# Sharing part of the edge-row gather with per-row DMAs issued from the SP and ACT queues

A Trainium2 kernel in raw Bass, reviewed for correctness before it was run.

## The reference

~~~python
import numpy as np
import jax
import jax.numpy as jnp
def _softmax(x, axis=-1):
    return jax.nn.softmax(x, axis=axis)
def _gelu(x):
    return jax.nn.gelu(x, approximate=True)
def _silu(x):
    return jax.nn.silu(x)
def _sigmoid(x):
    return jax.nn.sigmoid(x)
def _layernorm(x, axis=-1, eps=1e-05):
    m = jnp.mean(x, axis=axis, keepdims=True)
    v = jnp.var(x, axis=axis, keepdims=True)
    return (x - m) / jnp.sqrt(v + eps)
def _scatter_add(tgt, idx, src, axis=0):
    return tgt.at[idx].add(src)
def _segment_sum(src, seg, n):
    return jax.ops.segment_sum(src, seg, n)
kernel_name = 'mk_gnn_preln_d1_gnn_r8_ac0864'
def setup_inputs(seed: int=0):
    np.random.seed(seed)
    _w = jnp.asarray
    def _rec_inputs():
        import jax
        import jax.numpy as jnp
        _gk = jax.random.key(seed)
        x = -0.0005121 + 1.001 * jax.random.normal(jax.random.fold_in(_gk, 1), (12500, 64), jnp.float32)
        src = jax.random.randint(jax.random.fold_in(_gk, 2), (200000,), 0, 12500, jnp.int32)
        dst = jnp.minimum((12500 * jax.random.uniform(jax.random.fold_in(_gk, 3), (200000,)) ** 2.0).astype(jnp.int32), 99999)
        _o = jnp.argsort(dst, stable=True)
        src = src[_o]
        dst = dst[_o]
        return (x, src, dst)
    x, src, dst = _rec_inputs()
    def _L0_gnn_setup():
        import jax, jax.numpy as jnp
        import numpy as np
        N_NODES = 6250
        N_EDGES = 100000
        D_FEAT = 64
        D_HID = 128
        key = jax.random.key(seed)
        k_hid, k_w1, k_w2, k_src, k_dst = jax.random.split(key, 5)
        hid = jax.random.normal(k_hid, (N_NODES, D_FEAT), dtype=jnp.float32)
        W1 = jax.random.normal(k_w1, (2 * D_FEAT, D_HID), dtype=jnp.float32) * (1.0 / np.sqrt(2 * D_FEAT))
        b1 = jnp.zeros((D_HID,), dtype=jnp.float32)
        W2 = jax.random.normal(k_w2, (D_HID, D_FEAT), dtype=jnp.float32) * (1.0 / np.sqrt(D_HID))
        b2 = jnp.zeros((D_FEAT,), dtype=jnp.float32)
        src_idx = jax.random.randint(k_src, (N_EDGES,), 0, N_NODES, dtype=jnp.int64 if jax.config.jax_enable_x64 else jnp.int32)
        dst_idx = jax.random.randint(k_dst, (N_EDGES,), 0, N_NODES, dtype=jnp.int64 if jax.config.jax_enable_x64 else jnp.int32)
        return {'hid': hid, 'W1': W1, 'b1': b1, 'W2': W2, 'b2': b2, 'src_idx': src_idx, 'dst_idx': dst_idx}
    _L0_gnn_all = _L0_gnn_setup()
    _L0_gnn_in = {k: v for k, v in _L0_gnn_all.items() if k in ('W1', 'b1', 'W2', 'b2')}
    del _L0_gnn_all
    return {'x': x, 'src': src, 'dst': dst, 'L0_gnn_W1': _L0_gnn_in['W1'], 'L0_gnn_b1': _L0_gnn_in['b1'], 'L0_gnn_W2': _L0_gnn_in['W2'], 'L0_gnn_b2': _L0_gnn_in['b2']}
def reference(x, src, dst, L0_gnn_W1, L0_gnn_b1, L0_gnn_W2, L0_gnn_b2):
    import jax
    import jax.numpy as jnp
    def _L0_gnn_ref(hid, W1, b1, W2, b2, src_idx, dst_idx):
        import jax, jax.numpy as jnp
        import numpy as np
        N_NODES = 6250
        N_EDGES = 100000
        D_FEAT = 64
        D_HID = 128
        n_nodes = hid.shape[0]
        e = jnp.concatenate([hid[src_idx], hid[dst_idx]], axis=1)
        m = jax.nn.relu(e @ W1 + b1) @ W2 + b2
        s = jax.ops.segment_sum(m, dst_idx, num_segments=n_nodes)
        cnt = jax.ops.segment_sum(jnp.ones((m.shape[0],), dtype=m.dtype), dst_idx, num_segments=n_nodes)
        return s / jnp.maximum(cnt, 1.0)[:, None]
    h = jnp.maximum(_layernorm(x, axis=-1), 0.0)
    x = x + _L0_gnn_ref(h, L0_gnn_W1, L0_gnn_b1, L0_gnn_W2, L0_gnn_b2, src, dst)
    return x
_drawn_inputs = setup_inputs
def setup_inputs(seed=0):
    import zlib
    import numpy as np
    out = dict(_drawn_inputs(seed))
    spreads = {'L0_gnn_b1': (0.0, 0.1), 'L0_gnn_b2': (0.0, 0.1)}
    factors = {}
    for name, (base, spread) in spreads.items():
        noise = np.random.default_rng([zlib.crc32(name.encode()), seed]).standard_normal(out[name].shape)
        drawn = base * np.exp(spread * noise) if base else spread * noise
        out[name] = jnp.asarray(drawn.astype(out[name].dtype))
    for name, factor in factors.items():
        out[name] = (out[name] * factor).astype(out[name].dtype)
    return out
~~~

## The kernel before

This version passed the check below.

Parts that the change does not touch are left out, as marked.

~~~python
from contextlib import ExitStack
import concourse.bass as bass
from concourse import mybir
F32 = mybir.dt.float32
BF16 = mybir.dt.bfloat16
I32 = mybir.dt.int32
ALU = mybir.AluOpType
ACT = mybir.ActivationFunctionType
AX = mybir.AxisListType
NODES, FEAT, HID, EDGES = 12500, 64, 128, 200000
EPS = 1e-5
NP = 125
NT = NODES // NP
PAIRS = NT // 2
SPLIT = 112
UNIT = 4
UNITS = -(-PAIRS // UNIT)
LOADS = (0, 1, 3, 6, 9, UNITS)
STAGES, HS = 4, 2
WIN = 128
QE = 512
QUADS = -(-EDGES // QE)
FULL = EDGES // QE
REST = EDGES - FULL * QE
CHUNKS = -(-EDGES // 128)
QT = -(-QUADS // 128)
RAW, RAW_A = 10, 6
RAW_AFTER = {3: 1, 4: 3, 5: 5, 6: 7, 7: 9, 8: 11, 9: 12}
RING = 36
WINDOWS = 8
MEMBERS = 4
FAR = 255.0
PAD = 65535
MOST = NODES // WIN + 2
ACOLS = 12800
BT = 4
BATCHES = NT // BT
LATE = 4
RISE = NODES / (EDGES / QE) ** 2
def last_quad(b):
    if b == BATCHES - 1:
        return QUADS - 1
    n = 0
    while RISE * max(n + 1 - LATE, 0) ** 2 < BT * NP * (b + 1) + 1:
        n += 1
    return n
MEAN_AT = [min(last_quad(b) + 3, QUADS + 2) for b in range(BATCHES)]
STORES = (0, 4, 8, 12, 16, 20, 23, 24, BATCHES)
def gnn_kernel(nc, x, src, dst, W1, b1, W2, b2, out):
    p_table = nc.dram_tensor("p_table", [NODES, HID], F32).ap()
    q_table = nc.dram_tensor("q_table", [NODES + WIN, HID], F32).ap()
    ctx = ExitStack()
    with ctx:
        def sb(name, shape, dt=F32):
            return ctx.enter_context(nc.sbuf_tensor(name, shape, dt))
        def sem(name):
            return ctx.enter_context(nc.semaphore(name))
        def sems(names):
            return [sem(n) for n in names.split()]
        ident = sb("ident", [128, 128])
        ident16 = sb("ident16", [128, 128], BF16)
        ones16 = sb("ones16", [128, 1], BF16)
        columns = sb("columns", [128, WIN])
        rows_f = sb("rows_f", [128, 1])
        eps = sb("eps", [128, 1])
        zeros = sb("zeros", [128, 128])
        w1 = sb("w1", [128, 2, 2, HID])
        b1_all = sb("b1_all", [NP, HID])
        w2 = sb("w2", [HID, FEAT])
        fold = sb("fold", [FEAT + 1, FEAT + 1])
        xs = sb("xs", [NP, NT, FEAT])
        stats = sb("stats", [NP, NT, 6])
        raw_stats = sb("raw_stats", [128, 4 * RAW, 6])
        two, diff, var, rstd, shift_n = (sb(n, [NP, NT]) for n in ("two", "diff", "var", "rstd", "shift_n"))
        r_two, r_diff, r_var, r_rstd, r_shift = (
            sb(n, [128, 4 * RAW]) for n in ("r_two", "r_diff", "r_var", "r_rstd", "r_shift"))
        hs = sb("hs", [NP, HS, 2 * UNIT, FEAT])
        most, inverse = sb("most", [NP, 2, BT]), sb("inverse", [NP, 2, BT])
        acc = sb("acc", [128, ACOLS])
        sums = acc[0:FEAT + 1, :]
        sums_u = sb("sums_u", [HID, 2, WIN])
        NE = QT * QE
        ZERO_DVE, ZERO_ACT = (2 * NE, 2 * NE + 3800), (2 * NE + 3800, 2 * NE + 6600)
        src_f, dst_f = (acc[:, k * NE:(k + 1) * NE].rearrange("p (t e) -> p t e", t=QT) for k in range(2))
        src_i, dst_i = (acc[:, k * NE:(k + 1) * NE].bitcast(I32).rearrange("p (t e) -> p t e", t=QT) for k in range(2))
        low = sb("low", [128, QT])
        high = sb("high", [128, QT])
        span = sb("span", [128, QT])
        limit = sb("limit", [128, QT])
        early = sb("early", [128, QT])
        worst = sb("worst", [128, QT])
        real = sb("real", [128, QE])
        worst_i = real[0:1, :].bitcast(I32)
        widest = sb("widest", [1, 1], I32)
        shift = sb("shift", [128, MOST])
        base = sb("base", [128, QT * 128])
        base_i = sb("base_i", [1, QT * 128], I32)
        idx_raw = sb("idx_raw", [128, 4 * RAW], I32)
        src_e = sb("src_e", [128, QT * 512], I32)
        rel_e = sb("rel_e", [128, QT * 512])
        rel_q = sb("rel_q", [128, QT, QE], BF16)
        g = sb("g", [128, RING, 4 * HID])
        slots = g[:, :, :].rearrange("p k c -> p (k c)")
        P_AT, UNIT_COLS = RAW * 512, 2 * UNIT * HID
        HT_AT = RING * 512 - PAIRS * NP
        RAW_AT = HT_AT - 4 * RAW * FEAT
        HT_SLOT, RAW_SLOT = HT_AT // 512, RAW_AT // 512
        p_stage = [slots[0:NP, P_AT + k * UNIT_COLS:P_AT + (k + 1) * UNIT_COLS] for k in range(STAGES)]
        ht = slots[:, HT_AT:HT_AT + PAIRS * NP].rearrange("p (b n) -> p b n", n=NP)
        raw_h = slots[:, RAW_AT:RAW_AT + 4 * RAW * FEAT].rearrange("p (j f) -> p j f", f=FEAT)
        raw_t = sb("raw_t", [128, 2, 2, 128])
        spans_i = raw_t[0:1, :, :, :].rearrange("o n k e -> o (n k e)").bitcast(I32)
        work = sb("work", [128, STAGES * UNIT_COLS])
        q_stage = [work[0:NP, k * UNIT_COLS:(k + 1) * UNIT_COLS] for k in range(STAGES)]
# ... lines 115 to 118 left out
        bank = [ctx.enter_context(nc.psum_tensor(f"bank{i}", [128, 512], F32)) for i in range(8)]
# ... lines 120 to 126 left out
        w_in, b1_in, w2_in, b2_in, idx_in, src_in, dst_in, q_pad = sems(
            "w_in b1_in w2_in b2_in idx_in src_in dst_in q_pad")
        x_in = [sem(f"x_in{n}") for n in range(len(LOADS) - 1)]
        stats_done, two_done, diff_done, var_done, sq_done, m2_done, std_done, rstd_done, shift_done = sems(
            "stats_done two_done diff_done var_done sq_done m2_done std_done rstd_done shift_done")
        h_done, ht_psum, ht_done, p_psum, q_psum, p_staged, q_staged = sems(
            "h_done ht_psum ht_done p_psum q_psum p_staged q_staged")
        p_out, q_out = ([sem(f"{table}_out{k}") for k in range(STAGES)] for table in "pq")
        raw_in = sems("raw_in_a raw_in_b")
        raw_h_done, raw_psum, raw_turned, raw_p_psum, raw_p_done = sems(
            "raw_h_done raw_psum raw_turned raw_p_psum raw_p_done")
        src_cast, src_psum, src_table, dst_cast, dst_psum, dst_table, row_table = sems(
            "src_cast src_psum src_table dst_cast dst_psum dst_table row_table")
        low_done, high_done, real_done, span_done, limit_done, early_done, worst_done, base_psum, base_done, windows, \
            span_psum, span_done_i, worst_done_i, widest_done = sems(
                "low_done high_done real_done span_done limit_done early_done worst_done base_psum base_done windows "
                "span_psum span_done_i worst_done_i widest_done")
        v_zero, columns_done = sems("v_zero columns_done")
        gathered = [sem(f"gathered{k}") for k in range(RING)]
        window_in = [sem(f"window_in{k}") for k in range(WINDOWS)]
        row_done, spread_done, zq_done, z_done, r_done, u_psum, u_copied, v_psum, v_done = sems(
            "row_done spread_done zq_done z_done r_done u_psum u_copied v_psum v_done")
        o_psum, most_done, inverse_done, mean_done, out_done = sems("o_psum most_done inverse_done mean_done out_done")
        windows_shifted, windows_counted, rows_in, rows_used, w_loaded, m_made, m_turned, m_spread, q_spread, z_made, \
            r_made, u_made, u_moved, v_made, item_done, all_added = sems(
                "windows_shifted windows_counted rows_in rows_used w_loaded m_made m_turned m_spread q_spread z_made "
                "r_made u_made u_moved v_made item_done all_added")
        block = ctx.enter_context(nc.Block())
        x_v = x.rearrange("(b p j) f -> p b (j f)", p=NP, j=2)
        out_v = out.rearrange("(b p j) f -> p b (j f)", p=NP, j=2)
        p_v = p_table.rearrange("(b p j) h -> p b (j h)", p=NP, j=2)
        q_v = q_table[0:NODES, :].rearrange("(b p j) h -> p b (j h)", p=NP, j=2)
        def pairs(tiles):
            return tiles.rearrange("p (b j) f -> p b (j f)", j=2)
        def columns_of(table, t):
            return table[:, 512 * t:512 * (t + 1)].rearrange("e (q c) -> e c q", c=4)
        def tile_of(b):
            return b[:, :].rearrange("e (c q) -> e c q", c=4)
        def edges_of(table, t):
            if t == 0:
                return table[:, t, :].rearrange("q (e c) -> q c e", c=4)
            return table[:, t, :].rearrange("q (c e) -> q c e", c=4)
        def chunks_of(n):
            return CHUNKS - 4 * n if n == QUADS - 1 else 4
        def unit_pairs(u):
            return min(UNIT, PAIRS - UNIT * u)
        def banks_of(u):
            return -(-unit_pairs(u) // 2)
        def banks_to(u):
            return sum(banks_of(k) for k in range(u))
        def all_out(k):
            return 32 * len(range(k, UNITS, STAGES))
        def slot(n):
            return n % RING
        def rows_landed(n):
            return 64 * (n // RING - (slot(n) < RAW)) + 16 * chunks_of(n)
        def first_nodes(eng, n):
            _, nodes = nc.values_load_multi_w_load_instructions(
                base_i[0:1, n:min(n + 8, QUADS)], engines=[eng.engine], min_val=0, max_val=NODES - 1,
                skip_runtime_bounds_check_because="dst holds nodes")
            return nodes
        def if_one_window(eng, fast, general):
            eng.wait_ge(widest_done, 1)
            most_nodes = eng.value_load(widest[0:1, 0:1], min_val=0, max_val=NODES + WIN)
            with eng.If(most_nodes < WIN):
                fast()
            with eng.Else():
                general()
        def window_start(eng, low_n, j):
            return nc.s_assert_within(eng.snap(low_n + j * WIN), 0, NODES - 1, skip_runtime_bounds_check_because=
                                      "the quad's windows start at or below its largest dst")
        def first_rows_in(eng):
            eng.wait_ge(raw_p_done, RAW)
            for k in range(RAW, RING):
                eng.wait_ge(gathered[k], 64)
        def items(eng, per_quad, per_window, after=None):
            count_items = eng.alloc_register("items")
            eng.reg_mov(count_items, 1)
            eng.wait_ge(windows_counted, 1)
            with eng.Fori(0, QUADS) as n:
                if per_quad:
# ... lines 208 to 216 left out
        def _(sp):
            def load_edges(what, to, loaded):
                at = (QT - 1) * 128 * QE
                rows = FULL - (QT - 1) * 128
                sp.dma_start(to[:, 0:QT - 1, :],
                             what[0:at].rearrange("(t p e) -> p t e", p=128, e=QE)).then_inc(loaded, 16)
                sp.dma_start(to[0:rows, QT - 1, :],
                             what[at:at + rows * QE].rearrange("(p e) -> p e", e=QE)).then_inc(loaded, 16)
                sp.dma_start(to[rows:rows + 1, QT - 1, 0:REST],
                             what[FULL * QE:EDGES].rearrange("(p e) -> p e", p=1)).then_inc(loaded, 16)
            sp.dma_start(idx_raw[:, :].rearrange("p (n c) -> p n c", c=4),
                         src[0:RAW * QE].rearrange("(n p c) -> p n c", p=128, c=4)).then_inc(idx_in, 16)
            for n, (u, to) in enumerate(zip(LOADS, LOADS[1:])):
                b = slice(UNIT * u, min(UNIT * to, PAIRS))
                tiles = pairs(xs[:, 2 * b.start:2 * b.stop, :])
                sp.dma_start(tiles[0:SPLIT], x_v[0:SPLIT, b, :]).then_inc(x_in[n], 16)
                sp.dma_start(tiles[SPLIT:NP], x_v[SPLIT:NP, b, :]).then_inc(x_in[n], 16)
            sp.wait_ge(pads, 1)
            load_edges(src, src_i, src_in)
            def store_units(table, stage, staged, stored):
                for u in range(UNITS):
                    b = slice(UNIT * u, UNIT * u + unit_pairs(u))
                    rows = stage[u % STAGES].rearrange("p (b h) -> p b h", h=2 * HID)[:, 0:unit_pairs(u), :]
                    sp.wait_ge(staged, banks_to(u + 1))
                    sp.dma_start(table[0:SPLIT, b, :], rows[0:SPLIT]).then_inc(stored[u % STAGES], 16)
                    sp.dma_start(table[SPLIT:NP, b, :], rows[SPLIT:NP]).then_inc(stored[u % STAGES], 16)
            store_units(p_v, p_stage, p_staged, p_out)
            sp.wait_ge(pads, 2)
            load_edges(dst, dst_i, dst_in)
            sp.wait_ge(zeroed, 1)
            sp.dma_start(q_table[NODES:NODES + WIN, :], zeros[0:WIN, :]).then_inc(q_pad, 16)
            store_units(q_v, q_stage, q_staged, q_out)
            for k in range(STAGES):
                sp.wait_ge(q_out[k], all_out(k))
            sp.wait_ge(q_pad, 16)
            sp.wait_ge(windows, 1)
            def store_means(k):
                b, to = STORES[k], STORES[k + 1]
                tiles, s = pairs(xs[:, BT * b:BT * to, :]), slice(BT * b // 2, BT * to // 2)
                sp.wait_ge(mean_done, to)
                sp.dma_start(out_v[0:SPLIT, s, :], tiles[0:SPLIT]).then_inc(out_done, 16)
                sp.dma_start(out_v[SPLIT:NP, s, :], tiles[SPLIT:NP]).then_inc(out_done, 16)
            def fast():
                stores = 0
                for n in range(QUADS):
                    k = n % WINDOWS
                    if n >= WINDOWS:
                        sp.wait_ge(zq_done, n - WINDOWS + 1)
                    if n % 8 == 0:
                        firsts = first_nodes(sp, n)
                    sp.dma_start(qw[:, k, :], q_table[bass.ds(firsts[n % 8], WIN), :]).then_inc(window_in[k], 16)
                    if n == MEAN_AT[STORES[stores + 1] - 1] + WINDOWS + 3:
                        store_means(stores)
                        stores += 1
                while stores < len(STORES) - 1:
                    store_means(stores)
                    stores += 1
            def general():
                def load_general(n, j, m):
                    low_n = sp.value_load(base_i[0:1, bass.ds(n, 1)], min_val=0, max_val=NODES - 1)
                    at = window_start(sp, low_n, j)
                    sp.wait_ge(item_done, m)
                    sp.dma_start(qw[:, 0, :], q_table[bass.ds(at, WIN), :]).then_inc(w_loaded, 16)
                items(sp, None, load_general)
                for k in range(len(STORES) - 1):
                    store_means(k)
            if_one_window(sp, fast, general)
            sp.wait_ge(out_done, 32 * (len(STORES) - 1))
        @block.gpsimd
        def _(pool):
            nc.gpsimd.memset(ident[:, :], 0.0).then_inc(idents, 1)
            pool.wait_ge(idents, 1)
            nc.gpsimd.affine_select(out=ident[:, :], in_=ident[:, :], compare_op=ALU.not_equal, fill=1.0,
                                    base=0, pattern=[[-1, 128]], channel_multiplier=1).then_inc(idents, 1)
            nc.gpsimd.iota(columns[:, :], pattern=[[1, WIN]], base=0, channel_multiplier=0,
                           allow_small_or_imprecise_dtypes=True).then_inc(consts, 1)
            nc.gpsimd.iota(rows_f[:, :], pattern=[[0, 1]], base=0, channel_multiplier=1,
                           allow_small_or_imprecise_dtypes=True).then_inc(consts, 1)
            nc.gpsimd.iota(shift[:, :], pattern=[[WIN, MOST]], base=0, channel_multiplier=0,
                           allow_small_or_imprecise_dtypes=True).then_inc(consts, 1)
            pool.wait_ge(idx_in, 16)
            for n in range(RAW):
                if n in RAW_AFTER:
                    pool.wait_ge(ht_done, RAW_AFTER[n])
                for j in range(4 * n, 4 * n + 4):
                    nc.gpsimd.indirect_dma_start(
                        out=raw_h[:, j, :], out_offset=None, in_=x,
                        in_offset=bass.IndirectOffsetOnAxis(ap=idx_raw[:, j:j + 1], axis=0)).then_inc(raw_in[n >= RAW_A], 16)
            for k in range(STAGES):
                pool.wait_ge(p_out[k], all_out(k))
            def gather(n):
                if n == RAW or n % 128 == 0:
                    pool.wait_ge(src_table, n // 128 + 1)
                if n == RAW_SLOT:
                    pool.wait_ge(raw_psum, RAW)
                if n == HT_SLOT:
                    pool.wait_ge(q_psum, UNITS)
                if n >= RING:
                    pool.wait_ge(u_psum, n - RING + 1)
                for j in range(chunks_of(n)):
                    nc.gpsimd.indirect_dma_start(
                        out=g[:, slot(n), j * HID:(j + 1) * HID], out_offset=None, in_=p_table,
                        in_offset=bass.IndirectOffsetOnAxis(ap=src_e[:, 4 * n + j:4 * n + j + 1], axis=0))\
                        .then_inc(gathered[slot(n)], 16)
            def fast():
                for n in range(RING, QUADS):
                    gather(n)
            def general():
                first_rows_in(pool)
                pool.wait_ge(src_table, QT)
                for n in range(QUADS):
                    pool.wait_ge(rows_used, n + 1)
                    for j in range(4):
                        nc.gpsimd.indirect_dma_start(
                            out=g[:, 0, j * HID:(j + 1) * HID], out_offset=None, in_=p_table,
                            in_offset=bass.IndirectOffsetOnAxis(ap=src_e[:, 4 * n + j:4 * n + j + 1], axis=0))\
                            .then_inc(rows_in, 16)
            for n in range(RAW, RING):
# ... lines 335 to 337 left out
        def _(act):
            nc.scalar.preload_act_table(ACT.Sqrt)
            act.wait_ge(w1_zero, 1)
            for half in (0, 1):
                act.dma_start(w1[FEAT * half:FEAT * (half + 1), half, :, :],
                              W1.rearrange("(a f) h -> f a h", a=2)).then_inc(w_in, 16)
            act.dma_start(b1_all[:, :], b1.rearrange("(o h) -> o h", o=1).to_broadcast([NP, HID])).then_inc(b1_in, 16)
            act.dma_start(w2[:, :], W2).then_inc(w2_in, 16)
            act.wait_ge(fold_done, 1)
            act.dma_start(fold[FEAT:FEAT + 1, 0:FEAT], b2.rearrange("(o f) -> o f", o=1)).then_inc(b2_in, 16)
            act.wait_ge(zeroed, 1)
            def no_sums(at, to):
                nc.scalar.copy(sums[:, at:to], zeros[0:FEAT + 1, 0:1].to_broadcast([FEAT + 1, to - at]))\
                    .then_inc(v_zero, 1)
            no_sums(*ZERO_ACT)
            act.wait_ge(eps_there, 1)
            def root_of(n, rows, to):
                act.wait_ge(m2_done, n + 1)
                nc.scalar.activation(to, to, ACT.Sqrt, bias=eps[0:rows, :], scale=1.0 / FEAT).then_inc(std_done, 1)
            def load_root(n):
                s = slice(2 * UNIT * LOADS[n], min(2 * UNIT * LOADS[n + 1], NT))
                root_of(n, NP, var[:, s])
            def ht_of(u):
                b = slice(UNIT * u, UNIT * u + unit_pairs(u))
                act.wait_ge(ht_psum, u + 1)
                nc.scalar.activation(ht[:, b, :], h_bank[u % 2][:, 0:NP * unit_pairs(u)]
                                     .rearrange("p (b n) -> p b n", n=NP), ACT.Relu).then_inc(ht_done, 1)
            def p_of(u):
                act.wait_ge(p_psum, u + 1)
                if u >= STAGES:
                    act.wait_ge(p_out[u % STAGES], 32 * (u // STAGES))
                for m in range(banks_of(u)):
                    nc.scalar.copy(p_stage[u % STAGES][:, 512 * m:512 * (m + 1)],
                                   rows_bank[u % 2][m][0:NP, :]).then_inc(p_staged, 1)
            def src_of(t, b):
                act.wait_ge(src_psum, t + 1)
                nc.scalar.copy(columns_of(src_e, t), tile_of(b)).then_inc(src_table, 1)
            load_root(0)
# ... lines 376 to 384 left out
            def raw_h_of(n):
                act.wait_ge(shift_done, len(LOADS) + (n >= RAW_A))
                for j in range(4 * n, 4 * n + 4):
                    last = nc.scalar.activation(raw_h[:, j, :], raw_h[:, j, :], ACT.Relu,
                                                bias=r_shift[:, j:j + 1], scale=r_rstd[:, j:j + 1])
                last.then_inc(raw_h_done, 1)
            def raw_t_of(n):
                act.wait_ge(raw_psum, n + 1)
                if n >= 2:
                    act.wait_ge(raw_p_psum, n - 1)
                nc.scalar.copy(raw_t[:, n % 2, :, :],
                               h_bank[n % 2][:, 0:256].rearrange("p (k e) -> p k e", k=2)).then_inc(raw_turned, 1)
            def raw_p_of(n):
                act.wait_ge(raw_p_psum, n + 1)
                nc.scalar.copy(g[:, n, :], bank[6 + n % 2][:, :]).then_inc(raw_p_done, 1)
            root_of(len(LOADS) - 1, 128, r_var[:, 0:4 * RAW_A])
# ... lines 401 to 408 left out
            for t in range(1, QT):
                src_of(t, bank[6 + t % 2])
            act.wait_ge(base_psum, 1)
            nc.scalar.copy(base[:, :], bank[0][:, :]).then_inc(base_done, 1)
            no_sums(ZERO_ACT[1], ACOLS)
            act.wait_ge(dst_psum, QT)
            act.wait_ge(row_table, QT)
            no_sums(0, 2 * NE)
            def relu(n):
                w = HID * chunks_of(n)
                act.wait_ge(z_done, n + 1)
                nc.scalar.activation(g[:, slot(n), 0:w], g[:, slot(n), 0:w], ACT.Relu).then_inc(r_done, 1)
            def copy_sums(n):
                act.wait_ge(u_psum, n + 1)
                nc.scalar.copy(sums_u[:, n % 2, :], u_bank[n % 2][:, 0:WIN]).then_inc(u_copied, 1)
            def fast():
                for n in range(QUADS + 1):
                    if n < QUADS:
                        relu(n)
                    if n >= 1:
                        copy_sums(n - 1)
            def general():
                first_rows_in(act)
                def window_general(n, j, m):
                    act.wait_ge(m_turned, m)
                    nc.scalar.copy(spreads[0], row_bank[:, :]).then_inc(m_spread, 1)
                    act.wait_ge(z_made, m)
                    nc.scalar.activation(g[:, 2, :], g[:, 1, :], ACT.Relu).then_inc(r_made, 1)
                    act.wait_ge(u_made, m)
                    nc.scalar.copy(sums_u[:, 0, :], u_bank[0][:, 0:WIN]).then_inc(u_moved, 1)
                items(act, None, window_general)
            if_one_window(act, fast, general)
        @block.vector
        def _(dve):
# ... lines 443 to 452 left out
            def squares_of(n, st, a_two, a_diff, a_var):
# ... lines 454 to 457 left out
                dve.wait_ge(diff_done, n + 1)
                nc.vector.scalar_tensor_tensor(a_diff, a_diff, 16.0, a_diff, ALU.mult, ALU.mult).then_inc(sq_done, 1)
                dve.wait_ge(var_done, n + 1)
                dve.wait_ge(sq_done, n + 1)
                nc.vector.tensor_tensor(a_var, a_var, a_diff, ALU.add).then_inc(m2_done, 1)
            def scales_of(n, a_two, a_std, a_rstd, a_shift):
# ... lines 464 to 466 left out
                dve.wait_ge(two_done, n + 1)
                nc.vector.scalar_tensor_tensor(a_shift, a_two, -0.5, a_rstd, ALU.mult, ALU.mult).then_inc(shift_done, 1)
            def load_tiles(n):
                return slice(2 * UNIT * LOADS[n], min(2 * UNIT * LOADS[n + 1], NT))
# ... lines 471 to 492 left out
            for u in range(UNITS):
# ... lines 494 to 498 left out
                if u == 6:
                    dve.wait_ge(src_in, 48)
                    nc.vector.tensor_copy(src_f[:, 0, :], src_i[:, 0, :]).then_inc(src_cast, 1)
            def raw_scales(n, at, to):
                dve.wait_ge(raw_in[at > 0], 64 * (to - at))
                for j in range(4 * at, 4 * to):
                    last = nc.vector.bn_stats(raw_stats[:, j, :], raw_h[:, j, :])
# ... lines 506 to 528 left out
            dve.wait_ge(dst_cast, 1)
            nc.vector.tensor_reduce(low[:, :], dst_f[:, :, :], AX.X, ALU.min).then_inc(low_done, 1)
            nc.vector.tensor_reduce(high[:, 0:QT - 1], dst_f[:, 0:QT - 1, :], AX.X, ALU.max).then_inc(high_done, 1)
            nc.vector.scalar_tensor_tensor(real[:, :], dst_f[:, QT - 1, :], float(PAD), dst_f[:, QT - 1, :],
                                           ALU.is_lt, ALU.mult).then_inc(real_done, 1)
            dve.wait_ge(real_done, 1)
            nc.vector.tensor_reduce(high[:, QT - 1:QT], real[:, :], AX.X, ALU.max).then_inc(high_done, 1)
# ... lines 536 to 540 left out
            nc.vector.scalar_tensor_tensor(limit[:, :], limit[:, :], RISE, limit[:, :],
                                           ALU.mult, ALU.mult).then_inc(limit_done, 1)
            dve.wait_ge(high_done, 2)
            dve.wait_ge(low_done, 1)
# ... lines 545 to 549 left out
            nc.vector.scalar_tensor_tensor(worst[:, :], early[:, :], float(WIN), span[:, :],
                                           ALU.mult, ALU.add).then_inc(worst_done, 1)
            for t in range(QT):
                nc.vector.tensor_scalar(rel_q[:, t, :].rearrange("q (c e) -> q c e", c=4), edges_of(dst_f, t),
                                        low[:, t:t + 1], FAR, ALU.subtract, ALU.min).then_inc(row_table, 1)
            dve.wait_ge(span_psum, 2)
            nc.vector.tensor_copy(worst_i[:, :], bank[2][0:1, :]).then_inc(worst_done_i, 1)
            dve.wait_ge(worst_done_i, 1)
            nc.vector.tensor_reduce(widest[:, :], worst_i[:, 0:QUADS], AX.X, ALU.max).then_inc(widest_done, 1)
            nc.vector.tensor_copy(spans_i[:, :], bank[1][0:1, :]).then_inc(span_done_i, 1)
            dve.wait_ge(base_done, 1)
# ... lines 561 to 563 left out
                w = base[:, 128 * t:128 * (t + 1)].rearrange("e (o q) -> e o q", o=1)
                nc.vector.tensor_tensor(columns_of(rel_e, t), tile_of(bank[t % 2]), w.to_broadcast([128, 4, 128]),
                                        ALU.subtract).then_inc(dst_table, 1)
            dve.wait_ge(src_table, QT)
            nc.vector.tensor_copy(columns_p, columns[:, :]).then_inc(columns_done, 1)
            for k in range(STAGES):
                dve.wait_ge(q_out[k], all_out(k))
            def spread_of(n):
                w = 128 * chunks_of(n)
                dve.wait_ge(row_done, n + 1)
                nc.vector.tensor_scalar(spreads[n % 3][:, 0:w], row_bank[:, 0:w], rows_f[:, :], None,
                                        ALU.is_equal).then_inc(spread_done, 1)
            def members_of(n):
                if n >= MEMBERS:
                    dve.wait_ge(v_psum, n - MEMBERS + 1)
                nc.vector.tensor_tensor(member[:, n % MEMBERS, :, :],
                                        columns_p.unsqueeze(1).to_broadcast([128, 4, WIN]),
                                        rel_e[:, 4 * n:4 * n + 4].unsqueeze(2).to_broadcast([128, 4, WIN]),
                                        ALU.is_equal)
            def add_rows(n):
                w = HID * chunks_of(n)
                rows_n = g[:, slot(n), 0:w]
                dve.wait_ge(zq_done, n + 1)
                if n < RAW:
                    dve.wait_ge(raw_p_done, n + 1)
                else:
                    dve.wait_ge(gathered[slot(n)], rows_landed(n))
                nc.vector.tensor_tensor(rows_n, z_bank[n % 3][:, 0:w], rows_n, ALU.add).then_inc(z_done, 1)
            def add_sums(n, at):
                v = sums[:, bass.ds(at, WIN)]
                dve.wait_ge(v_psum, n + 1)
                nc.vector.tensor_tensor(v, v, v_bank, ALU.add).then_inc(v_done, 1)
            def means(b):
                k = b % 2
                dve.wait_ge(o_psum, b + 1)
                if b >= 2:
                    dve.wait_ge(mean_done, b - 1)
                nc.vector.tensor_scalar(most[:, k, :], o[:, :, FEAT], 1.0, None, ALU.max).then_inc(most_done, 1)
                dve.wait_ge(most_done, b + 1)
                nc.vector.reciprocal(inverse[:, k, :], most[:, k, :]).then_inc(inverse_done, 1)
# ... lines 604 to 609 left out
            def fast():
# ... lines 611 to 617 left out
                for n in range(QUADS + 4):
# ... lines 619 to 622 left out
                    if n + 1 < QUADS:
                        if n - 1 in MEAN_AT:
                            dve.wait_ge(o_psum, MEAN_AT.index(n - 1) + 1)
                        members_of(n + 1)
                    if 2 <= n < QUADS + 2:
# ... lines 628 to 633 left out
            def general():
# ... lines 635 to 660 left out
                def quad_done(n):
                    dve.sem_inc(rows_used, 1)
                dve.wait_ge(item_done, items(dve, None, window_general, quad_done))
                dve.sem_inc(all_added, 1)
                for b in range(BATCHES):
# ... lines 666 to 668 left out
        def _(pe):
            def turn_edges(table, t, to, psum):
                e = edges_of(table, t)
                for c in range(4):
                    last = nc.tensor.transpose(to[:, 128 * c:128 * (c + 1)], e[:, c, :], ident[:, :])
                last.then_inc(psum, 1)
            def transpose_h(u):
# ... lines 676 to 682 left out
                last.then_inc(ht_psum, 1)
            def products(u, half, psum, to):
                for i in range(unit_pairs(u)):
                    last = nc.tensor.matmul(to[i // 2][0:NP, 2 * HID * (i % 2):2 * HID * (i % 2 + 1)],
# ... lines 687 to 702 left out
            def products_q(u):
                pe.wait_ge(p_staged, banks_to(min(UNITS, UNITS - 1 + u)))
                if u >= 2:
                    pe.wait_ge(q_staged, banks_to(u - 1))
# ... lines 707 to 735 left out
            pe.wait_ge(src_cast, 2)
            pe.wait_ge(raw_p_done, RAW)
            for t in range(1, QT):
                if t >= 3:
                    pe.wait_ge(src_table, t - 1)
                turn_edges(src_f, t, bank[6 + t % 2], src_psum)
            pe.wait_ge(low_done, 1)
            pe.wait_ge(raw_turned, RAW)
            for t in range(QT):
                last = nc.tensor.matmul(bank[0][:, 128 * t:128 * (t + 1)], low[:, t:t + 1].to_broadcast([128, 128]),
# ... lines 746 to 771 left out
            def broadcast_rows(n):
# ... lines 773 to 775 left out
                nc.tensor.matmul(row_bank[:, 0:w], ident16[:, n % 128:n % 128 + 1].to_broadcast([128, 128]),
                                 rel_q[:, n // 128, 0:w], start=True, stop=True).then_inc(row_done, 1)
            def spread_q(n):
                pe.wait_ge(spread_done, n + 1)
# ... lines 780 to 785 left out
            def sum_edges(n):
                pe.wait_ge(r_done, n + 1)
                for c in range(chunks_of(n)):
                    last = nc.tensor.matmul(u_bank[n % 2][:, 0:WIN], g[:, slot(n), HID * c:HID * (c + 1)],
                                            member[:, n % MEMBERS, c, :], start=c == 0, stop=c == chunks_of(n) - 1)
                last.then_inc(u_psum, 1)
            def sum_counts(k, chunks):
                for c in range(chunks):
# ... lines 794 to 796 left out
            def times_w2(n):
# ... lines 798 to 801 left out
                nc.tensor.matmul(v_bank[0:FEAT, :], w2[:, :], sums_u[:, n % 2, :],
                                 start=True, stop=True).then_inc(v_psum, 1)
            def turn_sums(b):
                if b:
# ... lines 806 to 812 left out
            def fast():
# ... lines 814 to 816 left out
                for n in range(QUADS + 3):
# ... lines 818 to 825 left out
                    for b in range(BATCHES):
                        if MEAN_AT[b] == n:
                            pe.wait_ge(v_done, min(n - 1, QUADS))
                            turn_sums(b)
            def general():
                def window_general(n, j, m):
# ... lines 832 to 849 left out
                    nc.tensor.matmul(v_bank[0:FEAT, :], w2[:, :], sums_u[:, 0, :],
                                     start=True, stop=True).then_inc(v_made, 1)
                items(pe, None, window_general)
                pe.wait_ge(all_added, 1)
# ... lines 854 to 856 left out
_INS = ["x", "src", "dst", "L0_gnn_W1", "L0_gnn_b1", "L0_gnn_W2", "L0_gnn_b2"]
def kernel(**inputs):
# ... lines 859 to 864 left out
    for name in _INS:
        a = _np.ascontiguousarray(inputs[name])
        arrays[f"in_{name}_dram"] = a
        args.append(nc.dram_tensor(f"in_{name}_dram", a.shape, _mybir.dt.from_np(a.dtype), kind="ExternalInput").ap())
    out = nc.dram_tensor("out_0_dram", [NODES, FEAT], F32, kind="ExternalOutput").ap()
# ... lines 870 to 873 left out
~~~

## The change

The kernel fetches each quad's 512 source rows with four indirect DMAs from GpSimd. For 48 of the 391 quads the change leaves GpSimd three of them, and SP (28 quads) and ACT (20 quads) fetch the last 128 rows as single-row DMAs, a few per loop trip, well before the quad is consumed. The source indices are preloaded into `row_at` and scaled to byte offsets, so that each register holds an offset into `p_bytes` directly. `raw_stats` moves into the idle `sums_u`, which more than pays for the new table.

~~~diff
--- before.py
+++ after.py
@@ -3,8 +3,9 @@
 from concourse import mybir
 F32 = mybir.dt.float32
 BF16 = mybir.dt.bfloat16
 I32 = mybir.dt.int32
+U8 = mybir.dt.uint8
 ALU = mybir.AluOpType
 ACT = mybir.ActivationFunctionType
 AX = mybir.AxisListType
 NODES, FEAT, HID, EDGES = 12500, 64, 128, 200000
@@ -43,8 +44,15 @@
     n = 0
     while RISE * max(n + 1 - LATE, 0) ** 2 < BT * NP * (b + 1) + 1:
         n += 1
     return n
+ROW = 4 * HID
+SP_ROWS, SP_STEP, SP_AHEAD = 11, 12, 20
+ACT_ROWS, ACT_STEP, ACT_AHEAD = 8, 16, 27
+SP_QUADS = range(44, QUADS - SP_AHEAD + 3, SP_STEP)
+ACT_QUADS = range(53, QUADS - ACT_AHEAD + 4, ACT_STEP)
+ACT_QUADS = [q + (q in SP_QUADS) for q in ACT_QUADS]
+BY_ROW = [*SP_QUADS, *ACT_QUADS]
 MEAN_AT = [min(last_quad(b) + 3, QUADS + 2) for b in range(BATCHES)]
 STORES = (0, 4, 8, 12, 16, 20, 23, 24, BATCHES)
 def gnn_kernel(nc, x, src, dst, W1, b1, W2, b2, out):
     p_table = nc.dram_tensor("p_table", [NODES, HID], F32).ap()
@@ -69,17 +77,17 @@
         w2 = sb("w2", [HID, FEAT])
         fold = sb("fold", [FEAT + 1, FEAT + 1])
         xs = sb("xs", [NP, NT, FEAT])
         stats = sb("stats", [NP, NT, 6])
-        raw_stats = sb("raw_stats", [128, 4 * RAW, 6])
         two, diff, var, rstd, shift_n = (sb(n, [NP, NT]) for n in ("two", "diff", "var", "rstd", "shift_n"))
         r_two, r_diff, r_var, r_rstd, r_shift = (
             sb(n, [128, 4 * RAW]) for n in ("r_two", "r_diff", "r_var", "r_rstd", "r_shift"))
         hs = sb("hs", [NP, HS, 2 * UNIT, FEAT])
         most, inverse = sb("most", [NP, 2, BT]), sb("inverse", [NP, 2, BT])
         acc = sb("acc", [128, ACOLS])
         sums = acc[0:FEAT + 1, :]
         sums_u = sb("sums_u", [HID, 2, WIN])
+        raw_stats = sums_u[:, :, :].rearrange("p k w -> p (k w)")[:, 0:24 * RAW].rearrange("p (j s) -> p j s", s=6)
         NE = QT * QE
         ZERO_DVE, ZERO_ACT = (2 * NE, 2 * NE + 3800), (2 * NE + 3800, 2 * NE + 6600)
         src_f, dst_f = (acc[:, k * NE:(k + 1) * NE].rearrange("p (t e) -> p t e", t=QT) for k in range(2))
         src_i, dst_i = (acc[:, k * NE:(k + 1) * NE].bitcast(I32).rearrange("p (t e) -> p t e", t=QT) for k in range(2))
@@ -95,8 +103,9 @@
         shift = sb("shift", [128, MOST])
         base = sb("base", [128, QT * 128])
         base_i = sb("base_i", [1, QT * 128], I32)
         idx_raw = sb("idx_raw", [128, 4 * RAW], I32)
+        row_at = sb("row_at", [len(BY_ROW), 128], I32)
         src_e = sb("src_e", [128, QT * 512], I32)
         rel_e = sb("rel_e", [128, QT * 512])
         rel_q = sb("rel_q", [128, QT, QE], BF16)
         g = sb("g", [128, RING, 4 * HID])
@@ -141,8 +150,11 @@
             span_psum, span_done_i, worst_done_i, widest_done = sems(
                 "low_done high_done real_done span_done limit_done early_done worst_done base_psum base_done windows "
                 "span_psum span_done_i worst_done_i widest_done")
         v_zero, columns_done = sems("v_zero columns_done")
+        row_at_in, row_at_done, *rows_by = sems(
+            "row_at_in row_at_done rows_by_sp0 rows_by_sp1 rows_by_act0 rows_by_act1")
+        rows_by_sp, rows_by_act = rows_by[0:2], rows_by[2:4]
         gathered = [sem(f"gathered{k}") for k in range(RING)]
         window_in = [sem(f"window_in{k}") for k in range(WINDOWS)]
         row_done, spread_done, zq_done, z_done, r_done, u_psum, u_copied, v_psum, v_done = sems(
             "row_done spread_done zq_done z_done r_done u_psum u_copied v_psum v_done")
@@ -177,10 +189,26 @@
         def all_out(k):
             return 32 * len(range(k, UNITS, STAGES))
         def slot(n):
             return n % RING
+        def gathers_of(n):
+            return 0 if n < RAW else chunks_of(n) - (n in BY_ROW)
         def rows_landed(n):
-            return 64 * (n // RING - (slot(n) < RAW)) + 16 * chunks_of(n)
+            return 16 * sum(gathers_of(k) for k in range(slot(n), n + 1, RING))
+        p_bytes = p_table.rearrange("n h -> (n h)").bitcast(U8)
+        def load_rows(eng, n, quads, rows, ahead, loaded):
+            for i, q in enumerate(quads):
+                first = rows * (n + ahead - q)
+                if 0 <= first < 128:
+                    k, to = BY_ROW.index(q), min(128, first + rows)
+                    if first == 0:
+                        eng.wait_ge(u_psum, q - RING + 1)
+                    _, starts = nc.values_load_multi_w_load_instructions(
+                        row_at[k:k + 1, first:to], engines=[eng.engine], min_val=0, max_val=(NODES - 1) * ROW,
+                        skip_runtime_bounds_check_because="src holds nodes")
+                    for p, at in zip(range(first, to), starts):
+                        eng.dma_start(g[p:p + 1, slot(q), 3 * HID:4 * HID].bitcast(U8),
+                                      p_bytes[bass.ds(at, ROW)].rearrange("(o e) -> o e", o=1)).then_inc(loaded[i % 2], 16)
         def first_nodes(eng, n):
             _, nodes = nc.values_load_multi_w_load_instructions(
                 base_i[0:1, n:min(n + 8, QUADS)], engines=[eng.engine], min_val=0, max_val=NODES - 1,
                 skip_runtime_bounds_check_because="dst holds nodes")
@@ -242,8 +270,11 @@
                     sp.dma_start(table[SPLIT:NP, b, :], rows[SPLIT:NP]).then_inc(stored[u % STAGES], 16)
             store_units(p_v, p_stage, p_staged, p_out)
             sp.wait_ge(pads, 2)
             load_edges(dst, dst_i, dst_in)
+            for k, q in enumerate(BY_ROW):
+                edges = src[QE * q:QE * (q + 1)].rearrange("(o e c) -> o c e" if q < 128 else "(o c e) -> o c e", c=4, o=1)
+                sp.dma_start(row_at[k:k + 1, :], edges[:, 3, :], allow_slow_non_contiguous=True).then_inc(row_at_in, 16)
             sp.wait_ge(zeroed, 1)
             sp.dma_start(q_table[NODES:NODES + WIN, :], zeros[0:WIN, :]).then_inc(q_pad, 16)
             store_units(q_v, q_stage, q_staged, q_out)
             for k in range(STAGES):
@@ -257,15 +288,17 @@
                 sp.dma_start(out_v[0:SPLIT, s, :], tiles[0:SPLIT]).then_inc(out_done, 16)
                 sp.dma_start(out_v[SPLIT:NP, s, :], tiles[SPLIT:NP]).then_inc(out_done, 16)
             def fast():
                 stores = 0
+                sp.wait_ge(row_at_done, 1)
                 for n in range(QUADS):
                     k = n % WINDOWS
                     if n >= WINDOWS:
                         sp.wait_ge(zq_done, n - WINDOWS + 1)
                     if n % 8 == 0:
                         firsts = first_nodes(sp, n)
                     sp.dma_start(qw[:, k, :], q_table[bass.ds(firsts[n % 8], WIN), :]).then_inc(window_in[k], 16)
+                    load_rows(sp, n, SP_QUADS, SP_ROWS, SP_AHEAD, rows_by_sp)
                     if n == MEAN_AT[STORES[stores + 1] - 1] + WINDOWS + 3:
                         store_means(stores)
                         stores += 1
                 while stores < len(STORES) - 1:
@@ -276,8 +309,9 @@
                     low_n = sp.value_load(base_i[0:1, bass.ds(n, 1)], min_val=0, max_val=NODES - 1)
                     at = window_start(sp, low_n, j)
                     sp.wait_ge(item_done, m)
                     sp.dma_start(qw[:, 0, :], q_table[bass.ds(at, WIN), :]).then_inc(w_loaded, 16)
+                sp.wait_ge(row_at_done, 1)
                 items(sp, None, load_general)
                 for k in range(len(STORES) - 1):
                     store_means(k)
             if_one_window(sp, fast, general)
@@ -312,9 +346,9 @@
                 if n == HT_SLOT:
                     pool.wait_ge(q_psum, UNITS)
                 if n >= RING:
                     pool.wait_ge(u_psum, n - RING + 1)
-                for j in range(chunks_of(n)):
+                for j in range(gathers_of(n)):
                     nc.gpsimd.indirect_dma_start(
                         out=g[:, slot(n), j * HID:(j + 1) * HID], out_offset=None, in_=p_table,
                         in_offset=bass.IndirectOffsetOnAxis(ap=src_e[:, 4 * n + j:4 * n + j + 1], axis=0))\
                         .then_inc(gathered[slot(n)], 16)
@@ -421,13 +455,15 @@
             def copy_sums(n):
                 act.wait_ge(u_psum, n + 1)
                 nc.scalar.copy(sums_u[:, n % 2, :], u_bank[n % 2][:, 0:WIN]).then_inc(u_copied, 1)
             def fast():
+                act.wait_ge(row_at_done, 1)
                 for n in range(QUADS + 1):
                     if n < QUADS:
                         relu(n)
                     if n >= 1:
                         copy_sums(n - 1)
+                    load_rows(act, n, ACT_QUADS, ACT_ROWS, ACT_AHEAD, rows_by_act)
             def general():
                 first_rows_in(act)
                 def window_general(n, j, m):
                     act.wait_ge(m_turned, m)
@@ -572,8 +608,10 @@
                 w = 128 * chunks_of(n)
                 dve.wait_ge(row_done, n + 1)
                 nc.vector.tensor_scalar(spreads[n % 3][:, 0:w], row_bank[:, 0:w], rows_f[:, :], None,
                                         ALU.is_equal).then_inc(spread_done, 1)
+            dve.wait_ge(row_at_in, 16 * len(BY_ROW))
+            nc.vector.tensor_scalar(row_at[:, :], row_at[:, :], float(ROW), None, ALU.mult).then_inc(row_at_done, 1)
             def members_of(n):
                 if n >= MEMBERS:
                     dve.wait_ge(v_psum, n - MEMBERS + 1)
                 nc.vector.tensor_tensor(member[:, n % MEMBERS, :, :],
@@ -587,8 +625,11 @@
                 if n < RAW:
                     dve.wait_ge(raw_p_done, n + 1)
                 else:
                     dve.wait_ge(gathered[slot(n)], rows_landed(n))
+                for quads, loaded in ((SP_QUADS, rows_by_sp), (ACT_QUADS, rows_by_act)):
+                    if n in quads:
+                        dve.wait_ge(loaded[quads.index(n) % 2], 2048 * (quads.index(n) // 2 + 1))
                 nc.vector.tensor_tensor(rows_n, z_bank[n % 3][:, 0:w], rows_n, ALU.add).then_inc(z_done, 1)
             def add_sums(n, at):
                 v = sums[:, bass.ds(at, WIN)]
                 dve.wait_ge(v_psum, n + 1)
~~~

## The check

The check is the build for the chip, then a run in the instruction-level simulator with its race detector on. The run must end, and the outputs must be finite and agree with the reference within bounds. The ways it can end:

A. it passes
B. a data race: two accesses to the same memory (SBUF, PSUM or DRAM) that nothing orders, a PSUM bank conflict among them
C. a semaphore race: a wait that different increments can meet, or an increment or clear that is not ordered with a wait and can change what the wait sees
D. deadlock or hang: instructions wait on each other for ever, whether the build finds the cycle, the simulator stops, or the run times out
E. NaN or inf turns up in an output or on the way
F. wrong values: finite, but they differ from the reference by more than the check allows
G. a read of memory that was never written or still holds another tile's data, or an access out of bounds
H. the build refuses the kernel: no space, an operand or instruction that the hardware rules do not allow, or a check of the builder such as low-precision accumulation
I. the chip stops the program with an error

## The review, before the run

**Schedule.** `SP_QUADS` is 44, 56, …, 368 (28 quads). `ACT_QUADS` is 53, 69, …, 357 (20 quads), and the two never coincide. SP issues 11 rows a trip over trips q−20 to q−9. ACT issues 8 rows a trip over q−27 to q−12. All 128 rows are issued, and the last trips (359 and 345) lie inside the loops.

**Index layout.** Quads below 128 use `(o e c)` and later ones `(o c e)`, which matches `edges_of`. Row 3 is the column `src_e[:, 4n+3]`. The product `row_at * 512` is at most 6,399,488, below 2^24, so the fp32 multiply is exact. Safe.

**`row_at`.** 48 DMAs give 768, and DVE waits for `16 * len(BY_ROW)`. Both readers wait for `row_at_done`. Safe.

**`raw_stats` in `sums_u`.** It uses 240 of 256 columns. Its reads precede the raw scales, the raw products and thus `u_psum`, which `copy_sums` awaits. Safe.

**Reuse of g.** A row load starts after `eng.wait_ge(u_psum, q - RING + 1)`, the last read of the slot's previous occupant. Columns 384 to 511 are disjoint from GpSimd's three chunks. Safe.

**`p_table`.** SP has no direct `p_out` wait. At its first row load, n=24, it has `zq_done` ≥ 17. With three z banks that implies gathered quads were added, and GpSimd issued those after all of `p_out`. ACT's `z_done` wait implies the same. Safe, if `spread_q` guards its banks, which is not shown.

**`gathered`.** `rows_landed` now sums `gathers_of` over the slot's occupants. Raw quads add 0 to it and a BY_ROW quad adds 48. The next occupant is issued after `u_psum`. Safe.

**Deadlock.** SP at trip n waits for `u_psum` ≥ n−15, and the rows and windows that needs were issued earlier. ACT waits for n−8, already covered by `copy_sums`. Safe.

**`rows_by_sp` and `rows_by_act`.** This place deserves the least trust. Each engine has two semaphores, chosen by `loaded[i % 2]`, so quad i and quad i+2 share one. DVE waits for `2048 * (quads.index(n) // 2 + 1)`. That count names quad i's rows only if no row of quad i+2 can be issued before DVE has passed this wait or the issuing engine has itself waited for quad i's rows.

- ACT: quad i+2 is q+32, first issued at trip q+5. By then `relu(q+5)` has waited for `z_done` ≥ q+6, so `add_rows(q)` is past. Ordered.
- SP: quad i+2 is q+24, first issued at trip q+4. SP prefetches windows, so its wait there is `zq_done` ≥ (q+4)−8+1 = q−3. The slot wait asks only `u_psum` ≥ q−11. Neither implies `add_rows(q)`, which itself needs `zq_done` ≥ q+1.

Take q=44 and q=68, both on `rows_by_sp0`. SP reaches trip 48 with `zq_done` ≥ 41 and `u_psum` ≥ 33, and starts adding 16 per row for quad 68. DVE may still be several quads short of its wait for 2048 in `add_rows(44)`. Rows of quad 68 can then add to the count before DVE has passed this wait.

Issue from the same engine does not repair this. The Trainium skill's "DMA: Bandwidth & Descriptors" says completion is not FIFO per issuing engine and asks for one semaphore per in-flight slot. No other wait on `rows_by_sp0` comes before quad 68 is issued. The DMA semaphores `window_in`, `gathered` and `x_in` do keep that discipline. A third SP semaphore would suffice: q+36 starts at trip q+16, with `zq_done` ≥ q+9.

Values would probably still be right in a run, since quad 44's rows are issued a dozen trips earlier. A race detector should object.

**Build.** The U8 bitcasts, register loads from partitions 0 to 47, 11 live offsets and counts up to 28,672 are plausible but unproven. SBUF use falls by 448 bytes per partition.

Chances: A 24%, B 6%, C 57%, D 2%, E 1%, F 2%, G 1%, H 6%, I 1%.

Forecast: C

## The result

The version failed with a semaphore race.

~~~text
SemaphoreRace: SP (I-1441) increments semaphore 178:rows_by_sp0 from 2048 to 2064 and is not ordered after DVE (I-35714)'s wait for it >= 2048, which can be met by SP (I-452) (incremented it to 16), SP (I-453) (incremented it to 32), SP (I-454) (incremented it to 48), SP (I-455) (incremented it to 64), SP (I-456) (incremented it to 80), SP (I-457) (incremented it to 96), SP (I-458) (incremented it to 112), SP (I-459) (incremented it to 128), SP (I-460) (incremented it to 144), SP (I-461) (incremented it to 160), SP (I-462) (incremented it to 176), SP (I-492) (incremented it to 192), SP (I-493) (incremented it to 208), SP (I-494) (incremented it to 224), SP (I-495) (incremented it to 240), SP (I-496) (incremented it to 256), SP (I-497) (incremented it to 272), SP (I-498) (incremented it to 288), SP (I-499) (incremented it to 304), SP (I-500) (incremented it to 320), SP (I-501) (incremented it to 336), SP (I-502) (incremented it to 352), SP (I-532) (incremented it to 368), SP (I-533) (incremented it to 384), SP (I-534) (incremented it to 400), SP (I-535) (incremented it to 416), SP (I-536) (incremented it to 432), SP (I-537) (incremented it to 448), SP (I-538) (incremented it to 464), SP (I-539) (incremented it to 480), SP (I-540) (incremented it to 496), SP (I-541) (incremented it [cut]
~~~

## The repair

A later version passed the same check. Against the failing version:

~~~diff
--- before.py
+++ after.py
@@ -40,22 +40,22 @@
 RISE = NODES / (EDGES / QE) ** 2
 def last_quad(b):
     if b == BATCHES - 1:
         return QUADS - 1
     n = 0
     while RISE * max(n + 1 - LATE, 0) ** 2 < BT * NP * (b + 1) + 1:
         n += 1
     return n
 ROW = 4 * HID
-SP_ROWS, SP_STEP, SP_AHEAD = 11, 12, 20
-ACT_ROWS, ACT_STEP, ACT_AHEAD = 8, 16, 27
-SP_QUADS = range(44, QUADS - SP_AHEAD + 3, SP_STEP)
-ACT_QUADS = range(53, QUADS - ACT_AHEAD + 4, ACT_STEP)
+SP_ROWS, SP_STEP, SP_AHEAD = 11, 12, 13
+ACT_ROWS, ACT_STEP, ACT_AHEAD = 8, 16, 22
+SP_QUADS = range(44, QUADS - 2, SP_STEP)
+ACT_QUADS = range(53, QUADS - 2, ACT_STEP)
 ACT_QUADS = [q + (q in SP_QUADS) for q in ACT_QUADS]
 BY_ROW = [*SP_QUADS, *ACT_QUADS]
 MEAN_AT = [min(last_quad(b) + 3, QUADS + 2) for b in range(BATCHES)]
 STORES = (0, 4, 8, 12, 16, 20, 23, 24, BATCHES)
 def gnn_kernel(nc, x, src, dst, W1, b1, W2, b2, out):
     p_table = nc.dram_tensor("p_table", [NODES, HID], F32).ap()
     q_table = nc.dram_tensor("q_table", [NODES + WIN, HID], F32).ap()
     ctx = ExitStack()
     with ctx:
~~~

## Why

The fault is one counting semaphore shared by two sets of row loads, the second of which can start before DVE has passed its wait for the first. `load_rows` picks it with `loaded[i % 2]`, so SP's quads i and i+2 share one. `add_rows` consumes it with `2048 * (quads.index(n) // 2 + 1)`. That count stands for quad i's 128 rows only if no row of quad i+2 can add to it before DVE has passed the wait or SP has itself waited for quad i's rows.

The first such pair is 44 and 68, both on `rows_by_sp0`. The 128 rows of quad 44 add 16 each, which is 2048, and DVE waits for 2048 in `add_rows(44)`. With `SP_AHEAD` at 20, `first = rows * (n + ahead - q)` is 0 for quad 68 at trip 48. Its first row is therefore the 129th increment of that semaphore: the step "from 2048 to 2064" in the message. The tool's list of increments that can meet the wait comes in runs of 11, which fits `SP_ROWS`.

Two SP waits bear on that row, and both are too weak. At trip 48 the window prefetch waits `zq_done` ≥ 48 − 8 + 1 = 41. The slot wait asks `u_psum` ≥ 68 − 36 + 1 = 33. DVE's `add_rows(44)` itself needs `zq_done` ≥ 45, so neither wait shows that DVE has passed its 2048. The general form is trip q+4 with `zq_done` ≥ q−3.

In the repair the effective line is `SP_ROWS, SP_STEP, SP_AHEAD = 11, 12, 13`. Quad q+24 now starts at trip q+11, after SP has waited `zq_done` ≥ q+4. That means the product of quad q+3 is in its z bank. There are three banks (`z_bank[n % 3]`), so this product had to wait until `add_rows(q)` had emptied the bank. DVE's wait stands before that addition on its own queue, so it has been passed.

In general the bound is q + 17 − `SP_AHEAD` ≥ q + 4, so 13 is the largest value for which this argument holds with two semaphores and this step. The guard inside `spread_q` is its wait for `spread_done`; the order on DVE that it rests on is in lines left out, and the passing run fits it. This is a cure: the new increment really does come after the old wait, and the semaphore code itself is unchanged.

The other lines do not touch the fault. ACT was already ordered: quad q+32 started at trip q+5, after `relu(q+5)` had waited `z_done` ≥ q+6. `ACT_AHEAD` at 22 moves that start to q+10. The new range ends, `QUADS - 2`, add one quad on each engine (29 and 21), and every row is still issued inside the loops.

The evidence does not settle whether the failing version's values would have been wrong in the simulator, or what the shorter lead costs in time. A third SP semaphore with the old lead would also give an order by the same arithmetic (not run).

## On a chip

It likely could not show in the values: SP's `zq_done` ≥ 41 at trip 48 means that PE has waited for window 40, which SP loaded after quad 44's last rows. This rests on the Trainium skill's "DMA: Bandwidth & Descriptors", which says that a semaphore increment lands only after every earlier write from that SDMA engine. Quad 44's last rows are issued at trip 35 and quad 68's first at trip 48, and no chip run is shown.

## The review in hindsight

The review was right, and named the semaphore and the threshold that the tool reported, and the pair of quads that they fit. The deciding step was to ask for each engine separately what its first row of quad i+2 had waited for. It compared "`zq_done` ≥ (q+4)−8+1 = q−3" with the q+1 that `add_rows(q)` needs.

The ACT line shows why the separation mattered. The same two-semaphore scheme was sound there, because `relu` ties ACT to `z_done`, while SP runs ahead by the window prefetch.

It also did not accept issue from one engine as an order between completions. Its third-semaphore remedy was not the one taken, but its arithmetic holds (not run). The build doubts it listed, such as the U8 bitcasts and live offsets, did not come true: the version with the repair keeps them and passes.

## What to carry to other kernels

When semaphores rotate over loads issued ahead of use, find the first trip that increments a semaphore again. Show that a wait on the issuing engine before that increment implies the consumer has passed its previous wait. Do this for each issuing engine with its own lead, because the same rotation can be safe on an engine tied to the consumer and unsafe on one that prefetches. A wait that protects the destination slot need not protect the semaphore count.
